# Routed expert phase: unsigned 16-bit transport of packed token rows, pre-blanked slot regions and in-region tile windows

A Trainium2 kernel in raw Bass, reviewed for correctness before it was run.

## The reference

~~~python
import numpy as np
import jax
import jax.numpy as jnp
def _softmax(x, axis=-1):
    return jax.nn.softmax(x, axis=axis)
def _gelu(x):
    return jax.nn.gelu(x, approximate=True)
def _silu(x):
    return jax.nn.silu(x)
def _sigmoid(x):
    return jax.nn.sigmoid(x)
def _layernorm(x, axis=-1, eps=1e-05):
    m = jnp.mean(x, axis=axis, keepdims=True)
    v = jnp.var(x, axis=axis, keepdims=True)
    return (x - m) / jnp.sqrt(v + eps)
def _scatter_add(tgt, idx, src, axis=0):
    return tgt.at[idx].add(src)
def _segment_sum(src, seg, n):
    return jax.ops.segment_sum(src, seg, n)
kernel_name = 'mk_vit_tower_d1_tok_img768_r4_e442e7'
def setup_inputs(seed: int=0):
    np.random.seed(seed)
    _w = jnp.asarray
    def _rec_inputs():
        import jax
        import jax.numpy as jnp
        _rk = jax.random.key(seed)
        x = -0.000356955 + 1 * jax.random.normal(jax.random.fold_in(_rk, 1), (64, 3, 224, 224), jnp.float32)
        return x
    x = _rec_inputs()
    def _L0_tok_setup():
        import jax, jax.numpy as jnp
        import numpy as np
        IMAGE_SIZE = 224
        PATCH = 16
        EMBED = 192
        IN_FEAT = 3 * PATCH * PATCH
        NUM_PATCHES = (IMAGE_SIZE // PATCH) ** 2
        BATCH = 128
        def _patchify(x):
            B, C, H, Wd = x.shape
            p = PATCH
            Hp, Wp = (H // p, Wd // p)
            x = x.reshape(B, C, H, Wp, p)
            x = x.reshape(B, C, Hp, p, Wp, p)
            x = jnp.transpose(x, (0, 1, 2, 4, 5, 3))
            return x.reshape(B, NUM_PATCHES, IN_FEAT)
        key = jax.random.key(seed)
        k1, k2, k3 = jax.random.split(key, 3)
        x = jax.random.normal(k1, (BATCH, 3, IMAGE_SIZE, IMAGE_SIZE), dtype=jnp.float32)
        W = jax.random.normal(k2, (EMBED, IN_FEAT), dtype=jnp.float32) * (1.0 / np.sqrt(IN_FEAT))
        b = jax.random.normal(k3, (EMBED,), dtype=jnp.float32) * 0.01
        return {'x': x, 'W': W, 'b': b}
    _L0_tok_all = _L0_tok_setup()
    _L0_tok_in = {k: v for k, v in _L0_tok_all.items() if k in ('W', 'b')}
    del _L0_tok_all
    def _L0_attn_setup():
        import jax, jax.numpy as jnp
        import numpy as np
        from jax import lax
        NUM_HEADS = 12
        BETA = 0.2
        KS = 3
        LN_EPS = 1e-05
        key = jax.random.key(seed)
        k1, k2 = jax.random.split(key)
        B, N, C = (4, 256, 192)
        x = jax.random.normal(k1, (B, N, C), dtype=jnp.float32)
        qkv_w = jax.random.normal(k2, (3 * C, C), dtype=jnp.float32) * 0.02
        qkv_b = jnp.zeros((3 * C,), dtype=jnp.float32)
        ln_g = jnp.ones((C,), dtype=jnp.float32)
        ln_b = jnp.zeros((C,), dtype=jnp.float32)
        return {'x': x, 'qkv_w': qkv_w, 'qkv_b': qkv_b, 'ln_g': ln_g, 'ln_b': ln_b}
    _L0_attn_all = _L0_attn_setup()
    _L0_attn_in = {k: v for k, v in _L0_attn_all.items() if k in ('qkv_w', 'qkv_b', 'ln_g', 'ln_b')}
    del _L0_attn_all
    def _L0_ffn_setup():
        import jax, jax.numpy as jnp
        import numpy as np
        E = 8
        K = 2
        D = 192
        F = 4 * D
        key = jax.random.key(seed)
        ks = jax.random.split(key, 10)
        s_exp = 0.02
        return {'x': jax.random.normal(ks[0], (4, 256, D), jnp.float32), 'W1': jax.random.normal(ks[1], (E, F, D), jnp.float32) * s_exp, 'b1': jax.random.normal(ks[2], (E, F), jnp.float32) * s_exp, 'W2': jax.random.normal(ks[3], (E, D, F), jnp.float32) * s_exp, 'b2': jax.random.normal(ks[4], (E, D), jnp.float32) * s_exp, 'Wr1': jax.random.normal(ks[5], (D, D), jnp.float32) * s_exp, 'br1': jax.random.normal(ks[6], (D,), jnp.float32) * s_exp, 'Wr2': jax.random.normal(ks[7], (E, D), jnp.float32) * s_exp, 'br2': jax.random.normal(ks[8], (E,), jnp.float32) * s_exp}
    _L0_ffn_all = _L0_ffn_setup()
    _L0_ffn_in = {k: v for k, v in _L0_ffn_all.items() if k in ('W1', 'b1', 'W2', 'b2', 'Wr1', 'br1', 'Wr2', 'br2')}
    del _L0_ffn_all
    return {'x': x, 'L0_tok_W': _L0_tok_in['W'], 'L0_tok_b': _L0_tok_in['b'], 'L0_attn_qkv_w': _L0_attn_in['qkv_w'], 'L0_attn_qkv_b': _L0_attn_in['qkv_b'], 'L0_attn_ln_g': _L0_attn_in['ln_g'], 'L0_attn_ln_b': _L0_attn_in['ln_b'], 'L0_ffn_W1': _L0_ffn_in['W1'], 'L0_ffn_b1': _L0_ffn_in['b1'], 'L0_ffn_W2': _L0_ffn_in['W2'], 'L0_ffn_b2': _L0_ffn_in['b2'], 'L0_ffn_Wr1': _L0_ffn_in['Wr1'], 'L0_ffn_br1': _L0_ffn_in['br1'], 'L0_ffn_Wr2': _L0_ffn_in['Wr2'], 'L0_ffn_br2': _L0_ffn_in['br2']}
def reference(x, L0_tok_W, L0_tok_b, L0_attn_qkv_w, L0_attn_qkv_b, L0_attn_ln_g, L0_attn_ln_b, L0_ffn_W1, L0_ffn_b1, L0_ffn_W2, L0_ffn_b2, L0_ffn_Wr1, L0_ffn_br1, L0_ffn_Wr2, L0_ffn_br2):
    import jax
    import jax.numpy as jnp
    def _L0_tok_ref(x, W, b):
        import jax, jax.numpy as jnp
        import numpy as np
        IMAGE_SIZE = 224
        PATCH = 16
        EMBED = 192
        IN_FEAT = 3 * PATCH * PATCH
        NUM_PATCHES = (IMAGE_SIZE // PATCH) ** 2
        BATCH = 128
        def _patchify(x):
            B, C, H, Wd = x.shape
            p = PATCH
            Hp, Wp = (H // p, Wd // p)
            x = x.reshape(B, C, H, Wp, p)
            x = x.reshape(B, C, Hp, p, Wp, p)
            x = jnp.transpose(x, (0, 1, 2, 4, 5, 3))
            return x.reshape(B, NUM_PATCHES, IN_FEAT)
        patches = _patchify(x)
        return jnp.einsum('bnf,ef->bne', patches, W) + b
    def _L0_attn_ref(x, qkv_w, qkv_b, ln_g, ln_b):
        import jax, jax.numpy as jnp
        import numpy as np
        from jax import lax
        NUM_HEADS = 12
        BETA = 0.2
        KS = 3
        LN_EPS = 1e-05
        B, N, C = x.shape
        H = NUM_HEADS
        D = C // H
        mu = jnp.mean(x, axis=-1, keepdims=True)
        var = jnp.mean(jnp.square(x - mu), axis=-1, keepdims=True)
        xn = (x - mu) * lax.rsqrt(var + LN_EPS) * ln_g + ln_b
        qkv = xn @ qkv_w.T + qkv_b
        qkv = qkv.reshape(B, N, 3, H, D).transpose(2, 0, 3, 1, 4)
        q, k, v = (qkv[0], qkv[1], qkv[2])
        attn = jnp.einsum('bhnd,bhmd->bhnm', q, k) * D ** (-0.5)
        kernel = jnp.ones((KS, KS), dtype=attn.dtype).at[KS // 2, KS // 2].set(0.0)
        kernel = kernel.reshape(1, 1, KS, KS)
        neigh = lax.conv_general_dilated(attn.reshape(B * H, 1, N, N), kernel, window_strides=(1, 1), padding='SAME', dimension_numbers=('NCHW', 'OIHW', 'NCHW'))
        attn = attn - BETA * neigh.reshape(B, H, N, N)
        attn = jax.nn.softmax(attn - jnp.max(attn, axis=-1, keepdims=True), axis=-1)
        out = jnp.einsum('bhnm,bhmd->bhnd', attn, v)
        return out.transpose(0, 2, 1, 3).reshape(B, N, C)
    def _L0_ffn_ref(x, W1, b1, W2, b2, Wr1, br1, Wr2, br2):
        import jax, jax.numpy as jnp
        import numpy as np
        E = 8
        K = 2
        D = 192
        F = 4 * D
        h = jax.nn.relu(jnp.einsum('bsd,hd->bsh', x, Wr1) + br1)
        score = jnp.einsum('bsd,ed->bse', h, Wr2) + br2
        _, idx = jax.lax.top_k(score, K)
        mask = (jax.nn.one_hot(idx, E) > 0).any(axis=-2)
        w = jax.nn.softmax(jnp.where(mask, score, -jnp.inf), axis=-1)
        out = jnp.zeros_like(x)
        for e in range(E):
            mid = jax.nn.relu(jnp.einsum('bsd,fd->bsf', x, W1[e]) + b1[e])
            ye = jnp.einsum('bsf,df->bsd', mid, W2[e]) + b2[e]
            out = out + w[..., e:e + 1] * ye
        return out
    h = _L0_tok_ref(x, L0_tok_W, L0_tok_b)
    h = h + _L0_attn_ref(_layernorm(h, axis=-1), L0_attn_qkv_w, L0_attn_qkv_b, L0_attn_ln_g, L0_attn_ln_b)
    h = h + _L0_ffn_ref(_layernorm(h, axis=-1), L0_ffn_W1, L0_ffn_b1, L0_ffn_W2, L0_ffn_b2, L0_ffn_Wr1, L0_ffn_br1, L0_ffn_Wr2, L0_ffn_br2)
    return h
_drawn_inputs = setup_inputs
def setup_inputs(seed=0):
    import zlib
    import numpy as np
    out = dict(_drawn_inputs(seed))
    spreads = {'L0_attn_qkv_b': (0.0, 0.1), 'L0_attn_ln_g': (1.0, 0.6), 'L0_attn_ln_b': (0.0, 0.274)}
    factors = {'L0_tok_b': 4.61, 'L0_ffn_b1': 8.0, 'L0_ffn_b2': 4.072, 'L0_ffn_br1': 3.125}
    for name, (base, spread) in spreads.items():
        noise = np.random.default_rng([zlib.crc32(name.encode()), seed]).standard_normal(out[name].shape)
        drawn = base * np.exp(spread * noise) if base else spread * noise
        out[name] = jnp.asarray(drawn.astype(out[name].dtype))
    for name, factor in factors.items():
        out[name] = (out[name] * factor).astype(out[name].dtype)
    return out
~~~

## The kernel before

This version produced NaN or inf:

~~~text
NonfiniteError: row0 has 1 nan elements, 0.001953125%
~~~

Parts that the change does not touch are left out, as marked.

~~~python
from contextlib import ExitStack
import concourse.bass as bass
from concourse import mybir
F32 = mybir.dt.float32
F16 = mybir.dt.float16
BF16 = mybir.dt.bfloat16
U32 = mybir.dt.uint32
I32 = mybir.dt.int32
ALU = mybir.AluOpType
ACT = mybir.ActivationFunctionType
AX = mybir.AxisListType
P = 128
IMAGES = 64
TOKENS = 196
DIM = 192
HI = DIM - P
PATCH_DIM = 768
PCH = PATCH_DIM // P
HEADS = 12
HEAD_DIM = 16
HG = 4
GROUPS = HEADS // HG
ROWS = 2 * HEAD_DIM
HALF = TOKENS // 2
PAIR = 2
PAIRS = IMAGES // PAIR
COLS = PAIR * TOKENS
TILES = PAIR * 2
STEPS = GROUPS * PAIR
ALL_STEPS = PAIRS * STEPS
BETA = 0.2
EPS = 1e-5
SCALE = HEAD_DIM ** -0.5
PW = TOKENS + 2
PARTS = 3 * ROWS
STACK = PARTS + 2 * HG
MAX_SCALE = 64.0
W_SCALE = 2.0 ** 10
BODY_PAIRS = 2
BODY_STEPS = BODY_PAIRS * STEPS
BODIES = PAIRS // BODY_PAIRS
DRAIN = 3
EXPERTS = 8
HIDDEN = 768
FCH = HIDDEN // P
GT = 256
GTILES = GT // P
ROWS_ALL = IMAGES * TOKENS
FGROUPS = ROWS_ALL // GT
T = 512
TJ = T // P
NT = (2 * ROWS_ALL + EXPERTS * (T - 1)) // T
CAP = -(-ROWS_ALL // T) * T
XROW = 2 * DIM
TAIL = 8
ROW = XROW + 16
PACK = 5 * HIDDEN + 2 * FCH * DIM + DIM
RING = 4
LAG = 2
MID = 4
GATE_BLOCKS = 3
def wait(eng, sem, value):
    if not isinstance(value, int) or value > 0:
        eng.wait_ge(sem, value)
class Step:
# ... lines 66 to 92 left out
def attention_phase(nc, x_t, w_tok, w_qk_a, w_qk_b, w_v_a, w_v_b, b_tok, b_qk, b_v, ln_cols, row_consts, ident_in,
                    h_dram, att_dram):
    ctx = ExitStack()
    with ctx:
        def sb(name, shape, dt=F32):
            return ctx.enter_context(nc.sbuf_tensor(name, shape, dt))
        def ps(name, shape, dt=F32):
            return ctx.enter_context(nc.psum_tensor(name, shape, dt))
        def sem(name):
            return ctx.enter_context(nc.semaphore(name))
# ... lines 103 to 208 left out
        LOADS = [(wqk_a, w_qk_a), (wqk_b, w_qk_b), (wv_a, w_v_a), (wv_b, w_v_b), (btok, b_tok),
                 (bqk, b_qk), (bv, b_v), (lnc, ln_cols), (rowc, row_consts), (ident, ident_in)]
        STACKED = 16 * 3 * HG
        USES = 6
# ... lines 213 to 216 left out
        CONSTS = 10 + 2 + 8
# ... lines 218 to 275 left out
        def _(pe):
# ... lines 277 to 338 left out
            def transpose_back(st):
                if st.there:
                    pe.wait_ge(mixed_ready, st.s + 1)
                    pe.wait_ge(max_rows_ready, min(st.s + 3, ALL_STEPS) if isinstance(st.s, int) else st.s + 3)
                    wait(pe, att_ready, st.s)
                    for u in range(2):
                        last = nc.tensor.transpose(m_bank[0:HALF, u * P:(u + 1) * P],
                                                   mixed[st.odd][:, u * HALF:(u + 1) * HALF], ident[:])
                    last.then_inc(back_ready, 1)
            def head_cols(st, u=None):
                t0 = st.image * TOKENS + (0 if u is None else u * HALF)
                return slice(t0, t0 + (TOKENS if u is None else HALF))
# ... lines 351 to 456 left out
        def _(dve):
# ... lines 458 to 522 left out
            def take_h(pr, half):
                if pr.there:
# ... lines 525 to 529 left out
                    nc.vector.scalar_tensor_tensor(
                        h2, p_bank[half][0:HALF, 0:2 * DIM].rearrange("p (c e) -> p c e", c=2), 1.0 / W_SCALE,
                        btok[:].unsqueeze(1).to_broadcast([HALF, 2, DIM]), ALU.mult, ALU.add).then_inc(h_ready, 1)
            def statistics(pr, half):
                if pr.there:
# ... lines 535 to 549 left out
            def split_low(pr):
                if pr.there:
                    dve.wait_ge(x_high, 2 * (pr.u + 1))
                    nc.vector.tensor_tensor(x_al[:], xt_a[:], x_ah[:], ALU.subtract).then_inc(x_split, 2)
                    nc.vector.tensor_tensor(x_b[HI:P, :], xt_b[HI:P, :], x_b[HI:P, :], ALU.subtract
                                            ).then_inc(x_split, 2)
            def take_v(pr, im):
                if pr.there:
# ... lines 558 to 561 left out
                    nc.vector.tensor_tensor(
                        out, p_bank[im][0:HALF, 0:2 * DIM].rearrange("p (c h d) -> p c h d", c=2, h=HEADS),
                        bv[:].rearrange("p (h d) -> p h d", h=HEADS).unsqueeze(1)
                        .to_broadcast([HALF, 2, HEADS, HEAD_DIM]), ALU.add).then_inc(v_ready, 1)
            def add_tilde(pr, which):
                if pr.there:
# ... lines 568 to 622 left out
        def _(act):
# ... lines 624 to 653 left out
            def copy_max_rows(st):
                if st.there:
# ... lines 656 to 660 left out
                    nc.scalar.copy(out, max_tr[PARTS:STACK, :, 0:HALF].unsqueeze(1)
                                   .to_broadcast([STACK - PARTS, HG, 2, HALF])).then_inc(max_rows_ready, 1)
            def take_xt_b(pr):
                if pr.there:
# ... lines 665 to 740 left out
        def _(pool):
            def inverse_deviation(pr):
                if pr.there:
# ... lines 744 to 747 left out
                    pool.wait_ge(var_ready, 2 * pr.u + 1)
                    nc.gpsimd.tensor_tensor(var_eps[1][:], var_eps[0][:], eps_sq[:], ALU.add).then_inc(var_ready, 1)
                    pool.wait_ge(var_ready, 2 * pr.u + 2)
                    wait(pool, xn_ready, pr.u)
                    nc.gpsimd.tensor_tensor(rstd[:], var_eps[1][:], minus_half[:], ALU.pow).then_inc(rstd_ready, 1)
            def layernorm(pr):
                if pr.there:
                    pool.wait_ge(h_ready, 2 * (pr.u + 1))
                    nc.gpsimd.tensor_tensor(centred[:], h_buf[:], meanvar[:, :, 0:1].to_broadcast([HALF, TILES, DIM]),
                                            ALU.subtract).then_inc(centred_ready, 1)
                    wait(pool, xt_b_ready, pr.u)
                    pool.wait_ge(rstd_ready, pr.u + 1)
# ... lines 760 to 764 left out
            def split_patches(pr):
                if pr.there:
                    for tile in (2, 3):
                        cols = slice(tile * HALF, (tile + 1) * HALF)
                        pool.wait_ge(x_hi_ready, TILES * pr.u + tile + 1)
                        nc.gpsimd.tensor_tensor(x_lo[:, :, cols], x_buf[pr.q][:, :, cols], x_hi[:, :, cols],
                                                ALU.subtract).then_inc(x_lo_ready[1], 1)
            def add_beside(pr, which):
                if pr.there:
# ... lines 774 to 776 left out
                    nc.gpsimd.tensor_tensor(beside[:, tiles, :], padded[:, tiles, 0:TOKENS], padded[:, tiles, 2:PW],
                                            ALU.add).then_inc(beside_ready, 1)
            def take_low(pr, which):
                if pr.there:
# ... lines 781 to 812 left out
def expert_phase(nc, h_dram, att_dram, w1_a, w1_b, w2, b1, wr1_a, wr1_b, br1, wr2_a, wr2_b, br2, b2, expert_ids,
                 ident_in, packed, slots, total_rows, out):
    ctx = ExitStack()
    with ctx:
        def sb(name, shape, dt=F32):
            return ctx.enter_context(nc.sbuf_tensor(name, shape, dt))
        def ps(name, shape, dt=F32):
            return ctx.enter_context(nc.psum_tensor(name, shape, dt))
        def sem(name):
            return ctx.enter_context(nc.semaphore(name))
# ... lines 823 to 876 left out
        tiles_s = sb("tiles_s", [P, EXPERTS], I32)
        scan = [sb(f"scan{i}", [P, 4 + EXPERTS]) for i in range(4)]
        tile_no = sb("tile_no", [P, NT])
        row_no = sb("row_no", [P, TJ])
        dummy_no = sb("dummy_no", [P, TJ])
        past = sb("past", [P, NT, EXPERTS])
        past_tiles = sb("past_tiles", [P, NT, EXPERTS])
        expert_f = sb("expert_f", [P, NT])
        start_f = sb("start_f", [P, NT])
        local = sb("local", [P, NT])
        is_expert = sb("is_expert", [P, NT, EXPERTS])
        count_f = sb("count_f", [P, NT])
        left = sb("left", [P, NT])
        base_f = sb("base_f", [P, NT])
        base_g = sb("base_g", [P, NT])
        expert_i = sb("expert_i", [P, NT], I32)
        base_i = sb("base_i", [P, NT], I32)
        valid = sb("valid", [P, NT, TJ])
        keep = sb("keep", [P, NT, TJ], I32)
        unused = sb("unused", [P, NT, TJ])
        instead = sb("instead", [P, NT, TJ], I32)
        wst = [sb(f"wst{i}", [P, PACK], BF16) for i in range(2)]
        xT = [sb(f"xT{i}", [P, 3, T], BF16) for i in range(2)]
        xe = [sb(f"xe{i}", [HI + 3, T], BF16) for i in range(2)]
        tail = [sb(f"tail{i}", [P, TJ, TAIL], BF16) for i in range(2)]
        gate_m = sb("gate_m", [P, TJ])
        gate = [sb(f"gate{i}", [P, TJ]) for i in range(2)]
        kept = sb("kept", [P, TJ], I32)
        dest = [sb(f"dest{i}", [P, TJ], I32) for i in range(2)]
        mh = [sb(f"mh{i}", [P, T], BF16) for i in range(MID)]
        ml = [sb(f"ml{i}", [P, T], BF16) for i in range(MID)]
        y_out = [sb(f"y_out{i}", [P, TJ, DIM]) for i in range(2)]
        bank = [ps(f"bank{i}", [P, 512]) for i in range(8)]
        x_bank = [bank[i].rearrange("p (b n) -> p b n", b=2) for i in range(2)]
        r_bank = [bank[2 + i].rearrange("p (b n) -> p b n", b=2) for i in range(2)]
        score_bank = [bank[4 + i][:, 0:GTILES * EXPERTS].rearrange("p (j e) -> p j e", j=GTILES) for i in range(2)]
        place_bank = [bank[6 + i][:, 0:3 * EXPERTS].rearrange("p (j e) -> p j e", j=3) for i in range(2)]
# ... lines 914 to 936 left out
        lo_ready = sem("lo_ready2")
        token_ready = sem("token_ready")
        xt_ps_ready = sem("xt_ps_ready")
        xt_ready = sem("xt_ready")
        r1_ready = sem("r1_ready")
        rh_ready = sem("rh_ready")
        score_ps_ready = sem("score_ps_ready")
        routed = sem("routed")
        expd_ready = sem("expd_ready")
        gates_ready = sem("gates_ready")
        place_ps_ready = sem("place_ps_ready")
        placed = sem("placed")
        sent = [sem(f"sent{i}") for i in range(RING)]
        plan = sem("plan")
        w_in = [sem(f"w_in{i}") for i in range(2)]
        xT_in = [sem(f"xT_in{i}") for i in range(2)]
        tail_in = [sem(f"tail_in{i}") for i in range(2)]
        xe_ready = sem("xe_ready")
        gate_step = sem("gate_step")
        mid_ready = sem("mid_ready")
        mh_ready = sem("mh_ready")
        ml_ready = sem("ml_ready")
        used = sem("used")
        evicted = sem("evicted")
        added = sem("added")
        copied = sem("copied")
        SMALL = [(r1_a, wr1_a), (r1_b, wr1_b), (r1_bias, br1), (r2_a, wr2_a), (r2_b, wr2_b), (r2_bias, br2),
                 (ids, expert_ids), (ident, ident_in)]
        CONSTS = 17
        ROUTE = 10
        GATES = 4
        PLACE = 5
        PLAN = 24
        def groups(*stages):
            return [(g, stage) for g, stage in stages if 0 <= g < FGROUPS]
        def split_at(it):
            return it // 5 if it % 5 == 2 and it // 5 < EXPERTS else None
        block = ctx.enter_context(nc.Block())
        def by_tokens(dram):
            return dram[0:ROWS_ALL].rearrange("(g t) e -> g t e", t=GT)
        def rows(dram, g):
            return dram[g:g + 1].rearrange("o (p j) e -> p (o j) e", p=P)
        @block.sync
        def _(sp):
            def load_rows(g):
# ... lines 982 to 996 left out
                sp.dma_start(stage_m[i][HI:P], w1_a[0:HI, e]).then_inc(stage_in[i], 16)
                sp.dma_start(stage_n[i][0:HI], w1_a[HI:P, e]).then_inc(stage_in[i], 16)
                sp.dma_start(stage_n[i][HI:P], w1_b[HI:P, e]).then_inc(stage_in[i], 16)
                sp.dma_start(stage_2[i][:], w2[:, e].rearrange("p c n -> p (c n)")).then_inc(stage_in[i], 16)
            def store_expert(e):
                i = e % 2
                sp.wait_ge(w_hi_ready, 4 * (e + 1))
                sp.wait_ge(w1_lo_ready, 2 * (e + 1))
                sp.wait_ge(w2_lo_ready, e + 1)
                sp.wait_ge(consts_set, CONSTS)
                sp.dma_start(packed[e], pack[i][:]).then_inc(pack_stored[i], 16)
            load_rows(0)
            for dst, src in SMALL:
                sp.dma_start(dst[:], src).then_inc(small_in, 16)
            load_rows(1)
            sp.dma_start(b1_rows[:], b1).then_inc(b1_in, 16)
            sp.dma_start(b2_rows[:], b2[0:EXPERTS]).then_inc(b2_in, 16)
            load_expert(0)
            load_expert(1)
            for g in range(FGROUPS):
                store_rows(g)
                load_rows(g + 2)
                e = split_at(g - 1)
                if e is not None:
                    store_expert(e)
# ... lines 1022 to 1029 left out
            sp.dma_start(packed[:, 0:3, PACK - DIM:PACK], b2_split[:]).then_inc(bias_stored, 16)
            sp.wait_ge(bias_stored, 16 * (EXPERTS + 1))
            for s in range(RING):
                sp.wait_ge(sent[s], 64 * ((FGROUPS - s + RING - 1) // RING))
            sp.wait_ge(plan, PLAN)
            for i in range(NT):
                q = i % 2
                e = sp.value_load(expert_i[0:1, i:i + 1], min_val=0, max_val=EXPERTS - 1)
                at = sp.value_load(base_i[0:1, i:i + 1], min_val=0, max_val=EXPERTS * CAP - T)
                wait(sp, used, FCH * (i - 1))
                sp.dma_start(wst[q][:], packed[bass.ds(e, 1)].rearrange("o p n -> p (o n)")).then_inc(w_in[q], 16)
                wait(sp, xe_ready, i - 1)
                sp.dma_start_transpose(xT[q][:], slots[bass.ds(at, T), 0:XROW]).then_inc(xT_in[q], 16)
                wait(sp, gate_step, 4 * (i - 1))
                sp.dma_start(tail[q][:], slots[bass.ds(at, T), XROW:XROW + TAIL].rearrange("(j p) c -> p j c", p=P)
                             ).then_inc(tail_in[q], 16)
            sp.wait_ge(added, 16 * TJ * NT)
            sp.dma_start(out.rearrange("(a b) e -> a (b e)", b=16),
                         total_rows[0:ROWS_ALL].rearrange("(a b) e -> a (b e)", b=16)).then_inc(copied, 16)
            sp.wait_ge(copied, 16)
        @block.tensor
        def _(pe):
            pe.wait_ge(small_in, 16 * len(SMALL))
            def transpose_x(g):
                q = g % 2
# ... lines 1055 to 1093 left out
            for it in range(FGROUPS + 3):
                for g, stage in groups((it - 2, count), (it - 1, router_scores), (it, transpose_x), (it, router_hidden)):
                    stage(g)
            pe.wait_ge(plan, PLAN)
            def hidden(n):
                i, c = n // FCH, n % FCH
                q = i % 2
                if c == 0:
                    pe.wait_ge(w_in[q], 16 * (i // 2 + 1))
                    pe.wait_ge(xT_in[q], 16 * (i // 2 + 1))
                    pe.wait_ge(xe_ready, i + 1)
                wait(pe, ml_ready, n - MID + 1)
# ... lines 1106 to 1113 left out
            def project(n):
# ... lines 1115 to 1117 left out
                if c == 0:
                    wait(pe, evicted, TJ * i)
                high = wst[q][:, 5 * HIDDEN + c * DIM:5 * HIDDEN + (c + 1) * DIM]
                low = wst[q][:, 5 * HIDDEN + (FCH + c) * DIM:5 * HIDDEN + (FCH + c + 1) * DIM]
# ... lines 1122 to 1129 left out
                if c == FCH - 1:
                    for j in range(TJ):
                        last = nc.tensor.matmul(y_bank[j // 2][:, j % 2, 0:DIM], three[:], wst[q][:, PACK - DIM:PACK],
                                                start=False, stop=True, skip_group_check=True)
                last.then_inc(used, 1)
            for n in range(FCH * NT + LAG):
                if n < FCH * NT:
                    hidden(n)
                if n >= LAG:
                    project(n - LAG)
        @block.vector
        def _(dve):
            for s in range(RING):
                nc.vector.memset(row[s][:], 0.0).then_inc(consts_set, 1)
            for i in range(2):
                nc.vector.memset(xe[i][HI:HI + 3, :], 1.0).then_inc(consts_set, 1)
                nc.vector.memset(pack[i][:, 4 * HIDDEN:5 * HIDDEN], 0.0).then_inc(consts_set, 1)
                nc.vector.memset(pack[i][:, PACK - DIM:PACK], 0.0).then_inc(consts_set, 1)
            nc.vector.memset(minus_half[:], -0.5).then_inc(consts_set, 1)
            nc.vector.memset(eps[:], EPS).then_inc(consts_set, 1)
            nc.vector.memset(ones[:], 1.0).then_inc(consts_set, 1)
            nc.vector.memset(three[:], 0.0).then_inc(consts_set, 1)
            for s in range(4):
                nc.vector.memset(scan[s][:, 0:4], 0.0)
            dve.wait_ge(consts_set, 14)
# ... lines 1155 to 1170 left out
            dve.wait_ge(small_in, 16 * len(SMALL))
            nc.vector.tensor_scalar(first_slot[:], ids[:], float(CAP), None, ALU.mult).then_inc(consts_set, 1)
            dve.wait_ge(consts_set, 16)
            nc.vector.tensor_copy(carry[:], first_slot[:]).then_inc(consts_set, 1)
            dve.wait_ge(consts_set, CONSTS)
            def split_low(e):
                i = e % 2
                dve.wait_ge(w_hi_ready, 4 * (e + 1))
                nc.vector.tensor_tensor(pack[i][:, 3 * HIDDEN:4 * HIDDEN], stage_a[i][:], pack[i][:, 0:HIDDEN],
                                        ALU.subtract).then_inc(w1_lo_ready, 1)
                nc.vector.tensor_tensor(pack[i][0:HI, 4 * HIDDEN:5 * HIDDEN], stage_m[i][0:HI],
                                        pack[i][0:HI, HIDDEN:2 * HIDDEN], ALU.subtract).then_inc(w1_lo_ready, 1)
            def statistics(g):
                dve.wait_ge(y_ready, g + 1)
# ... lines 1185 to 1206 left out
            def route(g):
                q = g % 2
                dve.wait_ge(score_ps_ready, g + 1)
                nc.vector.tensor_tensor(score[:], score_bank[q], r2_bias[:], ALU.add).then_inc(routed, 1)
                dve.wait_ge(routed, ROUTE * g + 1)
                for j in range(GTILES):
                    nc.vector.max(top[:, j, :], score[:, j, :]).then_inc(routed, 1)
                dve.wait_ge(routed, ROUTE * g + 3)
                wait(dve, expd_ready, g - 1)
                nc.vector.tensor_tensor(gap[q][:], top[:, :, 1], top[:, :, 0], ALU.subtract).then_inc(routed, 1)
                for j in range(GTILES):
                    nc.vector.max_index(top_at[:, j, :], top[:, j, :], score[:, j, :]).then_inc(routed, 1)
                dve.wait_ge(routed, ROUTE * g + 6)
                wait(dve, gates_ready, GATES * (g - 1))
                nc.vector.tensor_copy(top_id[:], top_at[:, :, 0:2]).then_inc(routed, 1)
                wait(dve, sent[g % RING], 64 * (g // RING))
                nc.vector.tensor_copy(row[g % RING][:, :, XROW + 2:XROW + 4].bitcast(F32), top_at[:, :, 0:1]
                                      ).then_inc(routed, 1)
# ... lines 1225 to 1227 left out
                nc.vector.tensor_tensor(onehot[q][:], ids[:].unsqueeze(1).unsqueeze(1).to_broadcast(shape),
                                        top_id[:].unsqueeze(3).to_broadcast(shape), ALU.is_equal).then_inc(routed, 1)
                dve.wait_ge(routed, ROUTE * g + 9)
                wait(dve, place_ps_ready, g - 1)
                nc.vector.tensor_tensor(chosen[q][:], onehot[q][:, :, 0, :], onehot[q][:, :, 1, :], ALU.add
                                        ).then_inc(routed, 1)
            def gates(g):
                q = g % 2
                dve.wait_ge(expd_ready, g + 1)
                nc.vector.tensor_scalar(total[:], expd[q][:], 1.0, None, ALU.add).then_inc(gates_ready, 1)
                dve.wait_ge(gates_ready, GATES * g + 1)
                nc.vector.reciprocal(share[:], total[:]).then_inc(gates_ready, 1)
                dve.wait_ge(gates_ready, GATES * g + 2)
                other = row[g % RING][:, :, XROW + 6:XROW + 8].bitcast(F32).rearrange("p j o -> p (j o)")
                more = row[g % RING][:, :, XROW + 4:XROW + 6].bitcast(F32).rearrange("p j o -> p (j o)")
                nc.vector.tensor_tensor(other, expd[q][:], share[:], ALU.mult).then_inc(gates_ready, 1)
                dve.wait_ge(gates_ready, GATES * g + 3)
                nc.vector.tensor_tensor(more, share[:], other, ALU.subtract).then_inc(gates_ready, 1)
            def find_place(g):
                q = g % 2
# ... lines 1248 to 1251 left out
                dve.wait_ge(placed, PLACE * g + 1)
                nc.vector.tensor_tensor(carry[:], place_bank[q][:, 2, :], carry[:], ALU.add).then_inc(placed, 1)
                shape = [P, GTILES, 2, EXPERTS]
                nc.vector.tensor_tensor(picked[:], onehot[q][:], place[:].unsqueeze(2).to_broadcast(shape), ALU.mult
                                        ).then_inc(placed, 1)
                dve.wait_ge(placed, PLACE * g + 3)
                nc.vector.reduce_sum(spot_f[:].unsqueeze(3), picked[:], AX.X).then_inc(placed, 1)
                dve.wait_ge(placed, PLACE * g + 4)
                wait(dve, sent[g % RING], 64 * (g // RING))
                nc.vector.tensor_copy(spot[g % RING][:], spot_f[:]).then_inc(placed, 1)
            for it in range(FGROUPS + 3):
                for g, stage in groups((it, statistics), (it - 2, find_place), (it, layernorm), (it - 1, route),
# ... lines 1264 to 1268 left out
            def step(ins):
                ins.then_inc(plan, 1)
            dve.wait_ge(masks_set, 5)
            dve.wait_ge(placed, PLACE * FGROUPS)
            step(nc.vector.tensor_tensor(counts[:], carry[:], first_slot[:], ALU.subtract))
            dve.wait_ge(plan, 1)
            step(nc.vector.tensor_scalar(tiles_i[:], counts[:], float(T - 1), None, ALU.add))
            dve.wait_ge(plan, 2)
            step(nc.vector.tensor_scalar(tiles_s[:], tiles_i[:], 9, None, ALU.arith_shift_right))
            dve.wait_ge(plan, 3)
            step(nc.vector.tensor_copy(scan[0][:, 4:], tiles_s[:]))
            dve.wait_ge(plan, 4)
            for s, by in enumerate((1, 2, 4)):
                step(nc.vector.tensor_tensor(scan[s + 1][:, 4:], scan[s][:, 4:], scan[s][:, 4 - by:4 + EXPERTS - by],
                                             ALU.add))
                dve.wait_ge(plan, 5 + s)
            shape = [P, NT, EXPERTS]
            numbers = tile_no[:].unsqueeze(2).to_broadcast(shape)
            step(nc.vector.tensor_tensor(past[:], numbers, scan[3][:, 4:].unsqueeze(1).to_broadcast(shape), ALU.is_ge))
            dve.wait_ge(plan, 8)
            step(nc.vector.reduce_sum(expert_f[:].unsqueeze(2), past[:], AX.X))
            step(nc.vector.tensor_tensor(past_tiles[:], past[:], scan[0][:, 4:].unsqueeze(1).to_broadcast(shape),
                                         ALU.mult))
            dve.wait_ge(plan, 10)
            step(nc.vector.reduce_sum(start_f[:].unsqueeze(2), past_tiles[:], AX.X))
            step(nc.vector.tensor_tensor(is_expert[:], ids[:].unsqueeze(1).to_broadcast(shape),
                                         expert_f[:].unsqueeze(2).to_broadcast(shape), ALU.is_equal))
            dve.wait_ge(plan, 12)
            step(nc.vector.tensor_tensor(past[:], is_expert[:], counts[:].unsqueeze(1).to_broadcast(shape), ALU.mult))
            step(nc.vector.tensor_tensor(local[:], tile_no[:], start_f[:], ALU.subtract))
            dve.wait_ge(plan, 14)
            step(nc.vector.reduce_sum(count_f[:].unsqueeze(2), past[:], AX.X))
            step(nc.vector.tensor_scalar(base_f[:], expert_f[:], float(CAP), None, ALU.mult))
            dve.wait_ge(plan, 16)
            step(nc.vector.scalar_tensor_tensor(left[:], local[:], float(-T), count_f[:], ALU.mult, ALU.add))
            step(nc.vector.scalar_tensor_tensor(base_g[:], local[:], float(T), base_f[:], ALU.mult, ALU.add))
            dve.wait_ge(plan, 18)
            step(nc.vector.tensor_scalar(base_i[:], base_g[:], float(EXPERTS * CAP - T), None, ALU.min))
            step(nc.vector.tensor_scalar(expert_i[:], expert_f[:], float(EXPERTS - 1), None, ALU.min))
            shape = [P, NT, TJ]
            step(nc.vector.tensor_tensor(valid[:], left[:].unsqueeze(2).to_broadcast(shape),
                                         row_no[:].unsqueeze(1).to_broadcast(shape), ALU.is_gt))
            dve.wait_ge(plan, 21)
            step(nc.vector.tensor_scalar(keep[:], valid[:], -1.0, None, ALU.mult))
            step(nc.vector.tensor_scalar(unused[:], valid[:], -1.0, 1.0, ALU.mult, ALU.add))
            dve.wait_ge(plan, 23)
            step(nc.vector.tensor_tensor(instead[:], unused[:], dummy_no[:].unsqueeze(1).to_broadcast(shape),
                                         ALU.mult))
            dve.wait_ge(plan, PLAN)
            def take_low_mid(n):
                dve.wait_ge(mh_ready, n + 1)
                wait(dve, used, n - MID + 1)
                nc.vector.scalar_tensor_tensor(ml[n % MID][:], mid_bank[n % MID][:], 0.0, mh[n % MID][:],
                                               ALU.max, ALU.subtract).then_inc(ml_ready, 1)
            def tile_gates(i):
                q = i % 2
                words = tail[q][:].rearrange("p j c -> p (j c)").bitcast(F32).rearrange("p (j c) -> p j c", j=TJ)
                token = tail[q][:].rearrange("p j c -> p (j c)").bitcast(I32).rearrange("p (j c) -> p j c", j=TJ)
                dve.wait_ge(tail_in[q], 16 * (i // 2 + 1))
                wait(dve, added, 16 * TJ * (i - 1))
                nc.vector.scalar_tensor_tensor(gate_m[:], words[:, :, 1], expert_f[:, i:i + 1], words[:, :, 2],
                                               ALU.is_equal, ALU.mult).then_inc(gate_step, 1)
                nc.vector.tensor_tensor(kept[:], token[:, :, 0], keep[:, i, :], ALU.bitwise_and).then_inc(gate_step, 1)
                dve.wait_ge(gate_step, 4 * i + 2)
                nc.vector.tensor_tensor(gate[q][:], gate_m[:], words[:, :, 3], ALU.add).then_inc(gate_step, 1)
                nc.vector.tensor_tensor(dest[q][:], kept[:], instead[:, i, :], ALU.bitwise_or).then_inc(gate_step, 1)
            def evict(i):
# ... lines 1336 to 1338 left out
                for j in (2, 3):
                    nc.vector.tensor_scalar(y_out[q][:, j, :], y_bank[j // 2][:, j % 2, 0:DIM], gate[q][:, j:j + 1],
                                            None, ALU.mult).then_inc(evicted, 1)
            for n in range(FCH * NT + LAG):
                i, c = n // FCH, n % FCH
# ... lines 1344 to 1350 left out
        def _(act):
# ... lines 1352 to 1360 left out
            def take_high(g):
                q = g % 2
                act.wait_ge(xn_ready, g + 1)
                wait(act, sent[g % RING], 64 * (g // RING))
                nc.scalar.copy(row[g % RING][:, :, 0:DIM], xn[q][:]).then_inc(hi_ready, 1)
            def take_xt(g):
                q = g % 2
# ... lines 1368 to 1384 left out
            for it in range(FGROUPS + 3):
# ... lines 1386 to 1388 left out
                if e is not None:
                    split_high(e)
            act.wait_ge(plan, PLAN)
            def take_high_mid(n):
                act.wait_ge(mid_ready, n + 1)
                wait(act, used, n - MID + 1)
                nc.scalar.activation(mh[n % MID][:], mid_bank[n % MID][:], ACT.Relu).then_inc(mh_ready, 1)
            def evict(i):
                q = i % 2
                act.wait_ge(used, FCH * (i + 1))
                act.wait_ge(gate_step, 4 * (i + 1))
                wait(act, added, 16 * TJ * (i - 1))
                for j in (0, 1):
                    nc.scalar.mul(y_out[q][:, j, :], y_bank[j // 2][:, j % 2, 0:DIM], gate[q][:, j:j + 1]
# ... lines 1403 to 1410 left out
        def _(pool):
# ... lines 1412 to 1421 left out
            def sum_rows(g):
# ... lines 1423 to 1425 left out
                wait(pool, xn_ready, g - 1)
                nc.gpsimd.tensor_tensor(y_buf[q][:], h_in[q][:], a_in[q][:], ALU.add).then_inc(y_ready, 1)
            def inverse_deviation(g):
                pool.wait_ge(meanvar_ready, GTILES * (g + 1))
                nc.gpsimd.tensor_tensor(var_eps[:], meanvar[:, :, 1], eps[:], ALU.add).then_inc(var_ready, 1)
                pool.wait_ge(var_ready, g + 1)
                wait(pool, xn_ready, g)
                nc.gpsimd.tensor_tensor(rstd[:], var_eps[:], minus_half[:], ALU.pow).then_inc(rstd_ready, 1)
            def number_tokens(g):
                q = g % 2
                wait(pool, sent[g % RING], 64 * (g // RING))
                nc.gpsimd.iota(row[g % RING][:, :, XROW:XROW + 2].bitcast(I32), [[1, GTILES], [0, 1]], base=GT * g,
                               channel_multiplier=GTILES).then_inc(token_ready, 1)
            def send(g):
                q = g % 2
                pool.wait_ge(placed, PLACE * (g + 1))
                pool.wait_ge(gates_ready, GATES * (g + 1))
                pool.wait_ge(lo_ready, g + 1)
                pool.wait_ge(token_ready, g + 1)
                for j in range(GTILES):
                    for k in range(2):
                        nc.gpsimd.indirect_dma_start(
                            out=slots, out_offset=bass.IndirectOffsetOnAxis(ap=spot[g % RING][:, j, k:k + 1], axis=0),
                            in_=row[g % RING][:, j, :], in_offset=None).then_inc(sent[g % RING], 16)
            def split_low(e):
                i = e % 2
                pool.wait_ge(w_hi_ready, 4 * (e + 1))
                nc.gpsimd.tensor_tensor(pack[i][:, 5 * HIDDEN + FCH * DIM:PACK - DIM], stage_2[i][:],
                                        pack[i][:, 5 * HIDDEN:5 * HIDDEN + FCH * DIM], ALU.subtract
                                        ).then_inc(w2_lo_ready, 1)
            sum_rows(0)
            for it in range(FGROUPS + 3):
                for g, stage in groups((it, inverse_deviation), (it + 1, sum_rows), (it, number_tokens),
                                       (it - 2, send)):
                    stage(g)
                e = split_at(it)
# ... lines 1462 to 1464 left out
            def copy_edge(i):
                q = i % 2
                pool.wait_ge(xT_in[q], 16 * (i // 2 + 1))
                wait(pool, used, FCH * (i - 1))
                nc.gpsimd.tensor_copy(xe[q][0:HI, :], xT[q][0:HI, 1, :]).then_inc(xe_ready, 1)
            def add_rows(i):
                q = i % 2
                pool.wait_ge(evicted, TJ * (i + 1))
                pool.wait_ge(gate_step, 4 * (i + 1))
                if i == 0:
                    pool.wait_ge(y_stored[0], 16 * ((FGROUPS + 1) // 2))
                    pool.wait_ge(y_stored[1], 16 * (FGROUPS // 2))
                wait(pool, added, 16 * TJ * i)
                for j in range(TJ):
                    nc.gpsimd.indirect_dma_start(
                        out=total_rows,
                        out_offset=bass.IndirectOffsetOnAxis(ap=dest[q][:, j:j + 1].bitcast(U32), axis=0),
                        in_=y_out[q][:, j, :], in_offset=None, compute_op=ALU.add).then_inc(added, 16)
            pool.wait_ge(plan, PLAN)
            copy_edge(0)
            for i in range(NT):
                if i + 1 < NT:
                    copy_edge(i + 1)
                add_rows(i)
def build(nc, x_t, w_tok, w_qk_a, w_qk_b, w_v_a, w_v_b, b_tok, b_qk, b_v, ln_cols, row_consts, ident, w1_a, w1_b, w2, b1,
          wr1_a, wr1_b, br1, wr2_a, wr2_b, br2, b2, expert_ids, out):
    h_rows = nc.dram_tensor("h_rows", (PAIRS, TILES, HALF, DIM), F32).ap()
    att_rows = nc.dram_tensor("att_rows", (PAIRS, TILES, HALF, DIM), F32).ap()
    packed = nc.dram_tensor("packed", (EXPERTS, P, PACK), BF16).ap()
    slots = nc.dram_tensor("slots", (EXPERTS * CAP, ROW), BF16).ap()
    sums = nc.dram_tensor("sums", (ROWS_ALL + T, DIM), F32).ap()
    attention_phase(nc, x_t, w_tok, w_qk_a, w_qk_b, w_v_a, w_v_b, b_tok, b_qk, b_v, ln_cols, row_consts, ident,
                    h_rows, att_rows)
    def by_group(t):
        return t.rearrange("u c p e -> (u c p) e").rearrange("(g t) e -> g t e", t=GT)
    expert_phase(nc, by_group(h_rows), by_group(att_rows), w1_a, w1_b, w2, b1, wr1_a, wr1_b, br1, wr2_a, wr2_b, br2, b2,
                 expert_ids, ident, packed, slots, sums, out)
def layout(x, L0_tok_W, L0_tok_b, L0_attn_qkv_w, L0_attn_qkv_b, L0_attn_ln_g, L0_attn_ln_b, L0_ffn_W1, L0_ffn_b1,
           L0_ffn_W2, L0_ffn_b2, L0_ffn_Wr1, L0_ffn_br1, L0_ffn_Wr2, L0_ffn_br2):
    import numpy as np
    x = np.asarray(x).reshape(IMAGES, 3, 14, 16, 14, 16).transpose(0, 1, 2, 4, 5, 3)
    x = x.reshape(PAIRS, COLS, PCH, P).transpose(0, 3, 2, 1)
# ... lines 1507 to 1512 left out
    ln_cols = np.stack([g[:P], b[:P], np.tile(g[P:], 2), np.tile(b[P:], 2)], axis=1)
# ... lines 1514 to 1523 left out
    return {
# ... lines 1525 to 1528 left out
        "b_tok": np.tile(np.asarray(L0_tok_b), (HALF, 1)),
        "b_qk": qkv_b[order].T,
        "b_v": np.tile(qkv_b[2 * DIM:], (HALF, 1)),
# ... lines 1532 to 1535 left out
        "br1": np.stack([br1[:P], np.tile(br1[P:], 2)], axis=1),
        "wr2_a": wr2[:P], "wr2_b": wr2[P:],
        "br2": np.tile(np.asarray(L0_ffn_br2), (P, GTILES, 1)),
        "b2": np.pad(np.broadcast_to(np.asarray(L0_ffn_b2), (GATE_BLOCKS, EXPERTS, DIM)),
                     ((0, 0), (0, 32 - EXPERTS), (0, 0))).reshape(GATE_BLOCKS * 32, DIM),
        "expert_ids": np.tile(np.arange(EXPERTS, dtype=np.float32), (P, 1)),
    }
def kernel(**inputs):
# ... lines 1544 to 1548 left out
    for name, a in layout(**inputs).items():
        a = np.ascontiguousarray(a)
        arrays[f"in_{name}"] = a
        args[name] = nc.dram_tensor(f"in_{name}", a.shape, mybir.dt.from_np(a.dtype), kind="ExternalInput").ap()
    out = nc.dram_tensor("out_rows", (IMAGES * TOKENS, DIM), F32, kind="ExternalOutput").ap()
# ... lines 1554 to 1557 left out
~~~

## The change

Each packed token row mixes bf16 activations with the raw words of a token number, an expert number and two fp32 gates, so moving it as bf16 can show a NaN pattern that is only half of another word. The slot buffer, the tail tiles and the DMA views of the rows and of `xT` therefore become uint16.
Each expert's region now holds exactly `ROWS_ALL` rows, and its first `T` rows are zeroed before any scatter. The last tile of an expert with at least `T` rows slides back to end at its last filled row, so no tile loads slot rows that were never written; a lower row bound masks the rows already handled, and an upper one the blank rows.

~~~diff
--- before.py
+++ after.py
@@ -5,8 +5,9 @@
 F16 = mybir.dt.float16
 BF16 = mybir.dt.bfloat16
 U32 = mybir.dt.uint32
 I32 = mybir.dt.int32
+U16 = mybir.dt.uint16
 ALU = mybir.AluOpType
 ACT = mybir.ActivationFunctionType
 AX = mybir.AxisListType
 P = 128
@@ -49,9 +50,9 @@
 FGROUPS = ROWS_ALL // GT
 T = 512
 TJ = T // P
 NT = (2 * ROWS_ALL + EXPERTS * (T - 1)) // T
-CAP = -(-ROWS_ALL // T) * T
+CAP = ROWS_ALL
 XROW = 2 * DIM
 TAIL = 8
 ROW = XROW + 16
 PACK = 5 * HIDDEN + 2 * FCH * DIM + DIM
@@ -885,11 +886,17 @@
         start_f = sb("start_f", [P, NT])
         local = sb("local", [P, NT])
         is_expert = sb("is_expert", [P, NT, EXPERTS])
         count_f = sb("count_f", [P, NT])
-        left = sb("left", [P, NT])
-        base_f = sb("base_f", [P, NT])
-        base_g = sb("base_g", [P, NT])
+        wanted = sb("wanted", [P, NT])
+        latest = sb("latest", [P, NT])
+        offset = sb("offset", [P, NT])
+        low_row = sb("low_row", [P, NT])
+        high_row = sb("high_row", [P, NT])
+        expert_c = sb("expert_c", [P, NT])
+        above = sb("above", [P, NT, TJ])
+        below = sb("below", [P, NT, TJ])
+        blank = sb("blank", [P, TJ * ROW], U16)
         expert_i = sb("expert_i", [P, NT], I32)
         base_i = sb("base_i", [P, NT], I32)
         valid = sb("valid", [P, NT, TJ])
         keep = sb("keep", [P, NT, TJ], I32)
@@ -897,9 +904,9 @@
         instead = sb("instead", [P, NT, TJ], I32)
         wst = [sb(f"wst{i}", [P, PACK], BF16) for i in range(2)]
         xT = [sb(f"xT{i}", [P, 3, T], BF16) for i in range(2)]
         xe = [sb(f"xe{i}", [HI + 3, T], BF16) for i in range(2)]
-        tail = [sb(f"tail{i}", [P, TJ, TAIL], BF16) for i in range(2)]
+        tail = [sb(f"tail{i}", [P, TJ, TAIL], U16) for i in range(2)]
         gate_m = sb("gate_m", [P, TJ])
         gate = [sb(f"gate{i}", [P, TJ]) for i in range(2)]
         kept = sb("kept", [P, TJ], I32)
         dest = [sb(f"dest{i}", [P, TJ], I32) for i in range(2)]
@@ -945,8 +952,10 @@
         expd_ready = sem("expd_ready")
         gates_ready = sem("gates_ready")
         place_ps_ready = sem("place_ps_ready")
         placed = sem("placed")
+        blank_set = sem("blank_set")
+        blanked = sem("blanked")
         sent = [sem(f"sent{i}") for i in range(RING)]
         plan = sem("plan")
         w_in = [sem(f"w_in{i}") for i in range(2)]
         xT_in = [sem(f"xT_in{i}") for i in range(2)]
@@ -965,9 +974,9 @@
         CONSTS = 17
         ROUTE = 10
         GATES = 4
         PLACE = 5
-        PLAN = 24
+        PLAN = 29
         def groups(*stages):
             return [(g, stage) for g, stage in stages if 0 <= g < FGROUPS]
         def split_at(it):
             return it // 5 if it % 5 == 2 and it // 5 < EXPERTS else None
@@ -1005,8 +1014,12 @@
                 sp.wait_ge(w2_lo_ready, e + 1)
                 sp.wait_ge(consts_set, CONSTS)
                 sp.dma_start(packed[e], pack[i][:]).then_inc(pack_stored[i], 16)
             load_rows(0)
+            sp.wait_ge(blank_set, 1)
+            for e in range(EXPERTS):
+                sp.dma_start(slots[e * CAP:e * CAP + T].rearrange("(p j) c -> p (j c)", p=P), blank[:]
+                             ).then_inc(blanked, 16)
             for dst, src in SMALL:
                 sp.dma_start(dst[:], src).then_inc(small_in, 16)
             load_rows(1)
             sp.dma_start(b1_rows[:], b1).then_inc(b1_in, 16)
@@ -1038,9 +1051,9 @@
                 at = sp.value_load(base_i[0:1, i:i + 1], min_val=0, max_val=EXPERTS * CAP - T)
                 wait(sp, used, FCH * (i - 1))
                 sp.dma_start(wst[q][:], packed[bass.ds(e, 1)].rearrange("o p n -> p (o n)")).then_inc(w_in[q], 16)
                 wait(sp, xe_ready, i - 1)
-                sp.dma_start_transpose(xT[q][:], slots[bass.ds(at, T), 0:XROW]).then_inc(xT_in[q], 16)
+                sp.dma_start_transpose(xT[q][:].bitcast(U16), slots[bass.ds(at, T), 0:XROW]).then_inc(xT_in[q], 16)
                 wait(sp, gate_step, 4 * (i - 1))
                 sp.dma_start(tail[q][:], slots[bass.ds(at, T), XROW:XROW + TAIL].rearrange("(j p) c -> p j c", p=P)
                              ).then_inc(tail_in[q], 16)
             sp.wait_ge(added, 16 * TJ * NT)
@@ -1138,8 +1151,9 @@
                 if n >= LAG:
                     project(n - LAG)
         @block.vector
         def _(dve):
+            nc.vector.memset(blank[:], 0).then_inc(blank_set, 1)
             for s in range(RING):
                 nc.vector.memset(row[s][:], 0.0).then_inc(consts_set, 1)
             for i in range(2):
                 nc.vector.memset(xe[i][HI:HI + 3, :], 1.0).then_inc(consts_set, 1)
@@ -1297,22 +1311,30 @@
             step(nc.vector.tensor_tensor(past[:], is_expert[:], counts[:].unsqueeze(1).to_broadcast(shape), ALU.mult))
             step(nc.vector.tensor_tensor(local[:], tile_no[:], start_f[:], ALU.subtract))
             dve.wait_ge(plan, 14)
             step(nc.vector.reduce_sum(count_f[:].unsqueeze(2), past[:], AX.X))
-            step(nc.vector.tensor_scalar(base_f[:], expert_f[:], float(CAP), None, ALU.mult))
-            dve.wait_ge(plan, 16)
-            step(nc.vector.scalar_tensor_tensor(left[:], local[:], float(-T), count_f[:], ALU.mult, ALU.add))
-            step(nc.vector.scalar_tensor_tensor(base_g[:], local[:], float(T), base_f[:], ALU.mult, ALU.add))
-            dve.wait_ge(plan, 18)
-            step(nc.vector.tensor_scalar(base_i[:], base_g[:], float(EXPERTS * CAP - T), None, ALU.min))
-            step(nc.vector.tensor_scalar(expert_i[:], expert_f[:], float(EXPERTS - 1), None, ALU.min))
+            step(nc.vector.tensor_scalar(wanted[:], local[:], float(T), None, ALU.mult))
+            step(nc.vector.tensor_scalar(expert_c[:], expert_f[:], float(EXPERTS - 1), None, ALU.min))
+            dve.wait_ge(plan, 17)
+            step(nc.vector.tensor_scalar(latest[:], count_f[:], float(T), 0.0, ALU.subtract, ALU.max))
+            step(nc.vector.tensor_copy(expert_i[:], expert_c[:]))
+            dve.wait_ge(plan, 19)
+            step(nc.vector.tensor_tensor(offset[:], wanted[:], latest[:], ALU.min))
+            dve.wait_ge(plan, 20)
+            step(nc.vector.tensor_tensor(low_row[:], wanted[:], offset[:], ALU.subtract))
+            step(nc.vector.tensor_tensor(high_row[:], count_f[:], offset[:], ALU.subtract))
+            step(nc.vector.scalar_tensor_tensor(base_i[:], expert_c[:], float(CAP), offset[:], ALU.mult, ALU.add))
+            dve.wait_ge(plan, 23)
             shape = [P, NT, TJ]
-            step(nc.vector.tensor_tensor(valid[:], left[:].unsqueeze(2).to_broadcast(shape),
-                                         row_no[:].unsqueeze(1).to_broadcast(shape), ALU.is_gt))
-            dve.wait_ge(plan, 21)
+            numbers = row_no[:].unsqueeze(1).to_broadcast(shape)
+            step(nc.vector.tensor_tensor(above[:], numbers, low_row[:].unsqueeze(2).to_broadcast(shape), ALU.is_ge))
+            step(nc.vector.tensor_tensor(below[:], numbers, high_row[:].unsqueeze(2).to_broadcast(shape), ALU.is_lt))
+            dve.wait_ge(plan, 25)
+            step(nc.vector.tensor_tensor(valid[:], above[:], below[:], ALU.mult))
+            dve.wait_ge(plan, 26)
             step(nc.vector.tensor_scalar(keep[:], valid[:], -1.0, None, ALU.mult))
             step(nc.vector.tensor_scalar(unused[:], valid[:], -1.0, 1.0, ALU.mult, ALU.add))
-            dve.wait_ge(plan, 23)
+            dve.wait_ge(plan, 28)
             step(nc.vector.tensor_tensor(instead[:], unused[:], dummy_no[:].unsqueeze(1).to_broadcast(shape),
                                          ALU.mult))
             dve.wait_ge(plan, PLAN)
             def take_low_mid(n):
@@ -1441,13 +1463,15 @@
                 pool.wait_ge(placed, PLACE * (g + 1))
                 pool.wait_ge(gates_ready, GATES * (g + 1))
                 pool.wait_ge(lo_ready, g + 1)
                 pool.wait_ge(token_ready, g + 1)
+                if g == 0:
+                    pool.wait_ge(blanked, 16 * EXPERTS)
                 for j in range(GTILES):
                     for k in range(2):
                         nc.gpsimd.indirect_dma_start(
                             out=slots, out_offset=bass.IndirectOffsetOnAxis(ap=spot[g % RING][:, j, k:k + 1], axis=0),
-                            in_=row[g % RING][:, j, :], in_offset=None).then_inc(sent[g % RING], 16)
+                            in_=row[g % RING][:, j, :].bitcast(U16), in_offset=None).then_inc(sent[g % RING], 16)
             def split_low(e):
                 i = e % 2
                 pool.wait_ge(w_hi_ready, 4 * (e + 1))
                 nc.gpsimd.tensor_tensor(pack[i][:, 5 * HIDDEN + FCH * DIM:PACK - DIM], stage_2[i][:],
@@ -1490,9 +1514,9 @@
           wr1_a, wr1_b, br1, wr2_a, wr2_b, br2, b2, expert_ids, out):
     h_rows = nc.dram_tensor("h_rows", (PAIRS, TILES, HALF, DIM), F32).ap()
     att_rows = nc.dram_tensor("att_rows", (PAIRS, TILES, HALF, DIM), F32).ap()
     packed = nc.dram_tensor("packed", (EXPERTS, P, PACK), BF16).ap()
-    slots = nc.dram_tensor("slots", (EXPERTS * CAP, ROW), BF16).ap()
+    slots = nc.dram_tensor("slots", (EXPERTS * CAP, ROW), U16).ap()
     sums = nc.dram_tensor("sums", (ROWS_ALL + T, DIM), F32).ap()
     attention_phase(nc, x_t, w_tok, w_qk_a, w_qk_b, w_v_a, w_v_b, b_tok, b_qk, b_v, ln_cols, row_consts, ident,
                     h_rows, att_rows)
     def by_group(t):
~~~

## The check

The check is the build for the chip, then a run in the instruction-level simulator with its race detector on. The run must end, and the outputs must be finite and agree with the reference within bounds. The ways it can end:

A. it passes
B. a data race: two accesses to the same memory (SBUF, PSUM or DRAM) that nothing orders, a PSUM bank conflict among them
C. a semaphore race: a wait that different increments can meet, or an increment or clear that is not ordered with a wait and can change what the wait sees
D. deadlock or hang: instructions wait on each other for ever, whether the build finds the cycle, the simulator stops, or the run times out
E. NaN or inf turns up in an output or on the way
F. wrong values: finite, but they differ from the reference by more than the check allows
G. a read of memory that was never written or still holds another tile's data, or an access out of bounds
H. the build refuses the kernel: no space, an operand or instruction that the hardware rules do not allow, or a check of the builder such as low-precision accumulation
I. the chip stops the program with an error

## The review, before the run

**Cause of the earlier failure.** 1 / 0.001953125% is 51200 = 128 × 400, the size of one scatter source `row[g % RING][:, j, :]`. Token numbers stay below 12544 (0x3100), so neither half of one can be a bf16 NaN. The low half of an fp32 gate can. All DMAs on this path now use U16: the scatter source, `slots`, `tail` and the `xT` transpose destination. The arithmetic views `bitcast(F32)` and `bitcast(I32)` of `tail` keep their word positions. PE and Pool read `xT` as bf16, where only hi/lo activations or zeros arrive.

**Blanking.** DVE's first instruction sets `blank` and raises `blank_set` to 1. SP waits for that and issues 8 DMAs of [128, 1600], which equals 512 × 400. Pool waits `blanked` ≥ 16·8 = 128, the full total, before `send(0)`. Later sends follow on Pool. SP reads slots only after the full `sent` totals (13, 12, 12, 12 groups of 64). No cycle: DVE waits for nothing before the memset.

**Window arithmetic.**
- For c ≥ 512, `latest` = c − 512, so a window ends at or before c and holds only scattered rows.
- For c < 512, `offset` = 0 and the rest of the window is blank.
- For unused tiles, `expert_f` = 8, `count_f` = 0, `offset` = 0 and `high_row` = 0. Nothing is valid, and the base is expert 7's written head.
- The largest base is 7·12544 + 12032 = 99840 = `EXPERTS * CAP - T`, exactly the `value_load` limit.
- Repeated rows fall below `low_row` and get a dummy destination, so no token is added twice for one expert.

**Plan counts.** `count_f`, `wanted`, `expert_c` are 15–17; `latest`, `expert_i` 18–19; `offset` 20; `low_row`, `high_row`, `base_i` 21–23; `above`, `below` 24–25; `valid` 26; `keep`, `unused` 27–28; `instead` 29. Every read follows a wait covering its producer. `PLAN = 29` is used by all engines. `past` is rewritten only after wait 12, past its readers 9–10.

**Tile loop.** `wst`, `xT` and `tail` are reloaded only after `used` ≥ 6(i−1), `xe_ready` ≥ i−1 and `gate_step` ≥ 4(i−1). `evicted` is raised by ACT and DVE. Tile i's increments need PE to have passed `wait(pe, evicted, TJ * i)`, so early increments cannot meet a wait. `added` is serialized by Pool for each tile.

**Space and dtypes.** The new tiles cost under 6 KiB per partition, against a visible and estimated load well under 200 KiB. The transpose stays 2-byte on both sides, which is the width the Trainium skill's DMA page asks for. All plan integers are below 2^24, so fp32 is exact.

**Least trust: first-time traffic on DRAM.** The earlier run stopped at a scatter from `row0`, so most of the routing, planning and tile phases may be running under the simulator for the first time.

The first doubt is the dummy rows of `sums`. Invalid rows are added to rows 12544..13055 with `compute_op=ALU.add`. The visible `y_stored` waits (25 and 24 stores) cover only the 49 real groups, and no visible line initialises the dummy rows. The Trainium skill's DMA page says an accumulating DMA reads its destination, so these adds meet unwritten memory. The NaN stays out of `out`, which copies `total_rows[0:ROWS_ALL]`. It fails only if the destination of an accumulate is itself checked.

The second doubt is concurrent indirect DMAs into `slots` and `total_rows`, four at a time with no wait between them. Their actual rows are disjoint: ranks are unique, and tokens within one expert's tile are distinct. By the design of `instead`, dummies should be distinct per (p, j), though the `dummy_no` setup is not shown. Only a detector that takes the whole tensor as written would object.

**Numerics.** Gates keep fp32 through the U16 move. A router near-tie could flip a few tokens, but this change does not alter that.

A 0.46, B 0.14, C 0.02, D 0.03, E 0.18, F 0.07, G 0.05, H 0.04, I 0.01

Forecast: A

## The result

The version passed the check. It also gave the right result on a Trainium2 chip.

## Why

The earlier run reported 1 NaN and 0.001953125%, which gives 51200 elements. That is 128 × 400, one `row[g % RING][:, j, :]`, the scatter source in `send`. Read as bf16, a token number below 12544 shows no NaN, and an expert number stored as fp32 has a zero low half. The low half of a gate can be anything.

If those low bits are taken as uniform, 254 of 65536 patterns are bf16 NaNs. The 256 gate words of one source then give about one NaN, which agrees with the report.

**Dtype.** The change makes the path uint16 from end to end: the scatter source `.bitcast(U16)`, `slots`, `tail`, and `xT[q][:].bitcast(U16)`. Arithmetic still reads `tail` through `.bitcast(F32)` and `.bitcast(I32)`, so the words keep their positions. If one side had stayed bf16, the DMA would have been a cast. A cast would have altered the words, and the sync queue cannot do one (not run).

**Blank rows.** DVE's first instruction fills `blank` and raises `blank_set`, and SP waits for it. Eight DMAs then raise `blanked` to 128. Pool holds the first scatter behind `pool.wait_ge(blanked, 16 * EXPERTS)`. With that wait a zero write cannot land on top of a token row.

**Windows.**
- For an expert with c ≥ 512 rows, `offset` is at most c − 512, so every loaded row was scattered.
- For c < 512, `offset` is 0 and the rest of the window is blank.
- An unused tile has `expert_f` = 8 and `count_f` = 0, so it loads the head of expert 7's region and has no valid row.
- The largest base is 7 · 12544 + 12032 = 99840, exactly `EXPERTS * CAP - T`.

With `CAP = ROWS_ALL` and no sliding back, a full expert's last tile would start at row 12288 and end at 12800. That is past its 12544 rows, and for expert 7 past the tensor unless the base is clamped, as the old `ALU.min` on `base_i` did (not run).

**No double adds.** A tile that slides back reloads rows already handled. `low_row = wanted - offset` excludes them in `above`, so `keep` clears the token and `instead` supplies a dummy row. With only the upper bound those tokens would have been added twice for one expert, giving finite wrong sums (not run).

**Plan counts.** Steps 15 to 29 fall as follows: `count_f`, `wanted`, `expert_c` end at 17; `latest`, `expert_i` at 19; `offset` at 20; `low_row`, `high_row`, `base_i` at 23; `above`, `below` at 25; `valid` at 26; `keep`, `unused` at 28; `instead` at 29. Each wait covers the operands read next. Had `PLAN` stayed at 24, the last DVE wait would not have covered `instead`, which `tile_gates` reads (not run).

**Accumulates.** `wait(pool, added, 16 * TJ * i)` makes every tile wait for the 64 increments of each earlier one. A token that appears under two experts is therefore never added by two DMAs in flight.

**Not settled.** No run separates the dtype change from the blanking and the windows, so it is not shown that the old windows would have failed too. No printed line writes the dummy rows of `sums` before the first accumulate, and the setup of `dummy_no` is left out. The pass shows only that the check accepted them. The row counts of the experts are not shown either, so whether any expert used the blank rows is unknown.

## On a chip

The Trainium skill's page "DMA: Bandwidth & Descriptors" says that a repeated destination index in one accumulating scatter loses an addend, and that two transposing streams in flight together can corrupt both outputs with status ok, so such faults call for a comparison of values on the chip. In the printed code every `dma_start_transpose` is issued from SP, and the chip run gave the right result, though only for the inputs of that run. What the dummy rows of `sums` hold on a chip before the first accumulate rests on nothing shown, and the final copy `total_rows[0:ROWS_ALL]` leaves them out.

## The review in hindsight

The forecast was right. Two steps decided it: dividing the reported percentage into 51200 elements, which tied the NaN to one scatter source and, with token numbers ruled out, to the low half of a gate; and the window arithmetic with its three cases, which closed the unwritten slot rows and the bound of 99840.

The 0.18 on E rested on "no visible line initialises the dummy rows". That is true of the printed code, and the pass does not tell whether a left-out line fills them or the check allows the accumulate. The 0.14 on B went to scatters without waits between them. The review's own argument of unique ranks and distinct tokens holds for real rows, and it rightly marked the dummy rows as resting on a setup not printed.

One real gap is space: "a visible and estimated load well under 200 KiB" was not worked out. Its "under 6 KiB" holds for the net increase, 5664 bytes per partition once the three removed tiles are taken off; the new tiles alone take 6336 bytes.

## What to carry to other kernels

When a buffer packs words of several types, move it under an integer dtype of the same width on every DMA, and view it as float only where arithmetic reads it; a finiteness check on a float view can stop on half of another word. When a window is slid back to stay inside written rows, check three numbers: the largest base against the tensor's end, the case with fewer rows than a window, and the mask that drops rows already handled. When steps are added to a counted chain, recount each intermediate wait as well as the final total.
